# Re-homing the start-up staging of the one-hot tables and reordering the weight preparation around it

A Trainium2 kernel in raw Bass, reviewed for correctness before it was run.

## The reference

~~~python
import numpy as np
import jax
import jax.numpy as jnp
def _softmax(x, axis=-1):
    return jax.nn.softmax(x, axis=axis)
def _gelu(x):
    return jax.nn.gelu(x, approximate=True)
def _silu(x):
    return jax.nn.silu(x)
def _sigmoid(x):
    return jax.nn.sigmoid(x)
def _layernorm(x, axis=-1, eps=1e-05):
    m = jnp.mean(x, axis=axis, keepdims=True)
    v = jnp.var(x, axis=axis, keepdims=True)
    return (x - m) / jnp.sqrt(v + eps)
def _scatter_add(tgt, idx, src, axis=0):
    return tgt.at[idx].add(src)
def _segment_sum(src, seg, n):
    return jax.ops.segment_sum(src, seg, n)
kernel_name = 'mk_dlrm_tower_d1_rec_r8_64daf3'
def setup_inputs(seed: int=0):
    np.random.seed(seed)
    _w = jnp.asarray
    def _rec_inputs():
        import jax
        import jax.numpy as jnp
        _tk = jax.random.key(seed)
        ids = jnp.stack([jax.random.randint(jax.random.fold_in(_tk, 200 + f), (2048,), 0, v, jnp.int32) for f, v in enumerate([12500, 1250, 125000, 1000, 12500, 1000, 1000, 1000, 1000, 1250, 1250, 1000, 12500, 12500, 1250, 1000, 12500, 12500, 1000, 1250, 1000, 12500, 1250, 12500, 1250, 1250])], axis=1)
        tbl_0 = 0.05 * jax.random.normal(jax.random.fold_in(_tk, 500 + 0), (12500, 128), jnp.float32)
        tbl_1 = 0.05 * jax.random.normal(jax.random.fold_in(_tk, 500 + 1), (1250, 128), jnp.float32)
        tbl_2 = 0.05 * jax.random.normal(jax.random.fold_in(_tk, 500 + 2), (125000, 128), jnp.float32)
        tbl_3 = 0.05 * jax.random.normal(jax.random.fold_in(_tk, 500 + 3), (1000, 128), jnp.float32)
        tbl_4 = 0.05 * jax.random.normal(jax.random.fold_in(_tk, 500 + 4), (12500, 128), jnp.float32)
        tbl_5 = 0.05 * jax.random.normal(jax.random.fold_in(_tk, 500 + 5), (1000, 128), jnp.float32)
        tbl_6 = 0.05 * jax.random.normal(jax.random.fold_in(_tk, 500 + 6), (1000, 128), jnp.float32)
        tbl_7 = 0.05 * jax.random.normal(jax.random.fold_in(_tk, 500 + 7), (1000, 128), jnp.float32)
        tbl_8 = 0.05 * jax.random.normal(jax.random.fold_in(_tk, 500 + 8), (1000, 128), jnp.float32)
        tbl_9 = 0.05 * jax.random.normal(jax.random.fold_in(_tk, 500 + 9), (1250, 128), jnp.float32)
        tbl_10 = 0.05 * jax.random.normal(jax.random.fold_in(_tk, 500 + 10), (1250, 128), jnp.float32)
        tbl_11 = 0.05 * jax.random.normal(jax.random.fold_in(_tk, 500 + 11), (1000, 128), jnp.float32)
        tbl_12 = 0.05 * jax.random.normal(jax.random.fold_in(_tk, 500 + 12), (12500, 128), jnp.float32)
        tbl_13 = 0.05 * jax.random.normal(jax.random.fold_in(_tk, 500 + 13), (12500, 128), jnp.float32)
        tbl_14 = 0.05 * jax.random.normal(jax.random.fold_in(_tk, 500 + 14), (1250, 128), jnp.float32)
        tbl_15 = 0.05 * jax.random.normal(jax.random.fold_in(_tk, 500 + 15), (1000, 128), jnp.float32)
        tbl_16 = 0.05 * jax.random.normal(jax.random.fold_in(_tk, 500 + 16), (12500, 128), jnp.float32)
        tbl_17 = 0.05 * jax.random.normal(jax.random.fold_in(_tk, 500 + 17), (12500, 128), jnp.float32)
        tbl_18 = 0.05 * jax.random.normal(jax.random.fold_in(_tk, 500 + 18), (1000, 128), jnp.float32)
        tbl_19 = 0.05 * jax.random.normal(jax.random.fold_in(_tk, 500 + 19), (1250, 128), jnp.float32)
        tbl_20 = 0.05 * jax.random.normal(jax.random.fold_in(_tk, 500 + 20), (1000, 128), jnp.float32)
        tbl_21 = 0.05 * jax.random.normal(jax.random.fold_in(_tk, 500 + 21), (12500, 128), jnp.float32)
        tbl_22 = 0.05 * jax.random.normal(jax.random.fold_in(_tk, 500 + 22), (1250, 128), jnp.float32)
        tbl_23 = 0.05 * jax.random.normal(jax.random.fold_in(_tk, 500 + 23), (12500, 128), jnp.float32)
        tbl_24 = 0.05 * jax.random.normal(jax.random.fold_in(_tk, 500 + 24), (1250, 128), jnp.float32)
        tbl_25 = 0.05 * jax.random.normal(jax.random.fold_in(_tk, 500 + 25), (1250, 128), jnp.float32)
        _rk = jax.random.fold_in(_tk, 7)
        r_dense_output = -0.000520686 + 1.00062 * jax.random.normal(jax.random.fold_in(_rk, 101), (2048, 128), jnp.float32)
        W_top1 = 0.0405887 * jax.random.normal(jax.random.fold_in(_tk, 801), (607, 512), jnp.float32)
        W_top2 = 0.0441942 * jax.random.normal(jax.random.fold_in(_tk, 802), (512, 256), jnp.float32)
        W_top3 = 0.0625 * jax.random.normal(jax.random.fold_in(_tk, 803), (256, 1), jnp.float32)
        b_top1 = jnp.zeros((512,), jnp.float32)
        b_top2 = jnp.zeros((256,), jnp.float32)
        return (r_dense_output, ids, tbl_0, tbl_1, tbl_2, tbl_3, tbl_4, tbl_5, tbl_6, tbl_7, tbl_8, tbl_9, tbl_10, tbl_11, tbl_12, tbl_13, tbl_14, tbl_15, tbl_16, tbl_17, tbl_18, tbl_19, tbl_20, tbl_21, tbl_22, tbl_23, tbl_24, tbl_25, W_top1, b_top1, W_top2, b_top2, W_top3)
    r_dense_output, ids, tbl_0, tbl_1, tbl_2, tbl_3, tbl_4, tbl_5, tbl_6, tbl_7, tbl_8, tbl_9, tbl_10, tbl_11, tbl_12, tbl_13, tbl_14, tbl_15, tbl_16, tbl_17, tbl_18, tbl_19, tbl_20, tbl_21, tbl_22, tbl_23, tbl_24, tbl_25, W_top1, b_top1, W_top2, b_top2, W_top3 = _rec_inputs()
    def _L0_rec_setup():
        import jax, jax.numpy as jnp
        import numpy as np
        B, NUM_SPARSE, D = (2048, 26, 128)
        key = jax.random.key(seed)
        k1, k2 = jax.random.split(key)
        dense_output = jax.random.normal(k1, (B, D), dtype=jnp.float32)
        embeddings = jax.random.normal(k2, (B, NUM_SPARSE, D), dtype=jnp.float32)
        return {'dense_output': dense_output, 'embeddings': embeddings}
    _L0_rec_all = _L0_rec_setup()
    _L0_rec_in = {k: v for k, v in _L0_rec_all.items() if k in ()}
    del _L0_rec_all
    return {'r_dense_output': r_dense_output, 'ids': ids, 'tbl_0': tbl_0, 'tbl_1': tbl_1, 'tbl_2': tbl_2, 'tbl_3': tbl_3, 'tbl_4': tbl_4, 'tbl_5': tbl_5, 'tbl_6': tbl_6, 'tbl_7': tbl_7, 'tbl_8': tbl_8, 'tbl_9': tbl_9, 'tbl_10': tbl_10, 'tbl_11': tbl_11, 'tbl_12': tbl_12, 'tbl_13': tbl_13, 'tbl_14': tbl_14, 'tbl_15': tbl_15, 'tbl_16': tbl_16, 'tbl_17': tbl_17, 'tbl_18': tbl_18, 'tbl_19': tbl_19, 'tbl_20': tbl_20, 'tbl_21': tbl_21, 'tbl_22': tbl_22, 'tbl_23': tbl_23, 'tbl_24': tbl_24, 'tbl_25': tbl_25, 'W_top1': W_top1, 'b_top1': b_top1, 'W_top2': W_top2, 'b_top2': b_top2, 'W_top3': W_top3}
def reference(r_dense_output, ids, tbl_0, tbl_1, tbl_2, tbl_3, tbl_4, tbl_5, tbl_6, tbl_7, tbl_8, tbl_9, tbl_10, tbl_11, tbl_12, tbl_13, tbl_14, tbl_15, tbl_16, tbl_17, tbl_18, tbl_19, tbl_20, tbl_21, tbl_22, tbl_23, tbl_24, tbl_25, W_top1, b_top1, W_top2, b_top2, W_top3):
    import jax
    import jax.numpy as jnp
    def _L0_rec_ref(dense_output, embeddings):
        import jax, jax.numpy as jnp
        import numpy as np
        B, NUM_SPARSE, D = (2048, 26, 128)
        combined = jnp.concatenate([dense_output[:, None, :], embeddings], axis=1)
        interactions = jnp.einsum('bfd,bgd->bfg', combined, combined)
        F = combined.shape[1]
        iu, ju = jnp.triu_indices(F, k=1)
        interactions_flat = interactions[:, iu, ju]
        return jnp.concatenate([dense_output, interactions_flat], axis=1)
    e = jnp.stack([tbl_0[ids[:, 0]], tbl_1[ids[:, 1]], tbl_2[ids[:, 2]], tbl_3[ids[:, 3]], tbl_4[ids[:, 4]], tbl_5[ids[:, 5]], tbl_6[ids[:, 6]], tbl_7[ids[:, 7]], tbl_8[ids[:, 8]], tbl_9[ids[:, 9]], tbl_10[ids[:, 10]], tbl_11[ids[:, 11]], tbl_12[ids[:, 12]], tbl_13[ids[:, 13]], tbl_14[ids[:, 14]], tbl_15[ids[:, 15]], tbl_16[ids[:, 16]], tbl_17[ids[:, 17]], tbl_18[ids[:, 18]], tbl_19[ids[:, 19]], tbl_20[ids[:, 20]], tbl_21[ids[:, 21]], tbl_22[ids[:, 22]], tbl_23[ids[:, 23]], tbl_24[ids[:, 24]], tbl_25[ids[:, 25]]], axis=1)
    z = _L0_rec_ref(r_dense_output, e)
    z = z.reshape(z.shape[0], -1)
    h = jnp.concatenate([z, r_dense_output], axis=1)
    h = jnp.maximum(h @ W_top1 + b_top1, 0.0)
    h = jnp.maximum(h @ W_top2 + b_top2, 0.0)
    y = h @ W_top3
    return y
_drawn_inputs = setup_inputs
def setup_inputs(seed=0):
    import zlib
    import numpy as np
    out = dict(_drawn_inputs(seed))
    spreads = {'b_top1': (0.0, 0.1), 'b_top2': (0.0, 0.1)}
    factors = {}
    for name, (base, spread) in spreads.items():
        noise = np.random.default_rng([zlib.crc32(name.encode()), seed]).standard_normal(out[name].shape)
        drawn = base * np.exp(spread * noise) if base else spread * noise
        out[name] = jnp.asarray(drawn.astype(out[name].dtype))
    for name, factor in factors.items():
        out[name] = (out[name] * factor).astype(out[name].dtype)
    return out
~~~

## The kernel before

This version passed the check below.

~~~python
from contextlib import ExitStack
import concourse.bass as bass
import numpy as np
from concourse import mybir
P = 128
B, D = 2048, 128
TABLES = 26
SLOTS = TABLES + 1
TILES = B // P
PAIR = 2 * P
STEPS = B // PAIR
ONEHOT_TABLES = [3, 5, 6, 7, 8, 11, 15, 18, 20, 1]
ROWS_OF = {3: 1000, 5: 1000, 6: 1000, 7: 1000, 8: 1000, 11: 1000, 15: 1000, 18: 1000, 20: 1000, 1: 1250}
GATHERED = [t for t in range(TABLES) if t not in ONEHOT_TABLES]
ONE, GATH = len(ONEHOT_TABLES), len(GATHERED)
SLOT_TABLES = GATHERED + ONEHOT_TABLES
CHUNK_ROWS = 125
CHUNKS = [ROWS_OF[t] // CHUNK_ROWS for t in ONEHOT_TABLES]
CHUNK_BASE = [sum(CHUNKS[:u]) for u in range(ONE)]
ALL_CHUNKS = sum(CHUNKS)
HALVES = 2
HALF = [c // HALVES for c in CHUNKS]
ONEHOT_BUFFERS = 4
UNIT_HALVES = HALVES * ONE
GROUP = 4
GROUPS = [range(s, s + GROUP) for s in range(0, GATH, GROUP)]
assert GATH % GROUP == 0
NG = len(GROUPS)
FIRST_ONEHOT = 1 + GATH
SPAN = 32
SHARE = P // SPAN
QUADS = P // SHARE
HALF_QUADS = QUADS // 2
SIDE = SLOTS - 1
PAIRS = SLOTS * (SLOTS - 1) // 2
TWOS = SIDE // 2
FILLED = TWOS * (TWOS + 1)
COLUMNS = 3 * P // 2
LANES = 2 * QUADS
H1, H2 = 512, 256
N1 = H1 // P
TURNS = [list(range(m, min(m + 4, TWOS))) for m in range(0, TWOS, 4)]
NT = len(TURNS)
WORK = 3
PAIR_FILLS = [(0, 1), (2,)]
TURN_BANK = [(n + 1) % WORK for n in range(NT)]
PAIR_BANK = [2, 1]
H1_BANK = [0, 1]
H2_BANK = 0
GRAM_BANK = [[2, 0], [2, 1]]
SPLIT_PRODUCTS = [(0, 0), (1, 0), (0, 1)]
AHEAD = 2
IN_EMB_T = 7
TURNS_ACT, TURNS_DVE = [n for n in range(NT) if n % 2 == 0], [n for n in range(NT) if n % 2]
def pair_base(m):
    return m * (m + 1)
def build(nc, dense_t, ids, ids_t, tables, w1, w2, b2, w3, y):
    f32, f32r, f16, i32 = mybir.dt.float32, mybir.dt.float32r, mybir.dt.float16, mybir.dt.int32
    ALU = mybir.AluOpType
    ACT = mybir.ActivationFunctionType
    ids_v = ids.rearrange("(p t) f -> p t f", t=TILES)
    ctx = ExitStack()
    with ctx:
        def sb(name, shape, dt=f32):
            return ctx.enter_context(nc.sbuf_tensor(name, shape, dt))
        def sem(name):
            return ctx.enter_context(nc.semaphore(name))
        emb = sb("emb", [P, 2, GATH, D])
        emb_t = sb("emb_t", [P, 2, P, SPAN])
        ids_sb = sb("ids_sb", [P, 2, TABLES], i32)
        dense_sb = sb("dense_sb", [P, PAIR])
        dense_in = sb("dense_in", [P, 2, PAIR], f32r)
        hi = sb("hi", [CHUNK_ROWS, ALL_CHUNKS, D], f32r)
        lo = sb("lo", [CHUNK_ROWS, ALL_CHUNKS, D], f32r)
        onehot = sb("onehot", [CHUNK_ROWS, ONEHOT_BUFFERS, max(HALF), PAIR], f32r)
        ids_b = sb("ids_b", [P, ONE, PAIR], i32)
        row_i = {c: sb(f"row_i{c}", [P, c], i32) for c in sorted(set(CHUNKS))}
        ident = sb("ident", [P, P])
        gram = sb("gram", [P, SIDE, 2, QUADS])
        pairs_home = sb("pairs", [P, max(SHARE * COLUMNS, max(CHUNKS) * D)])
        pairs = pairs_home[:, 0:SHARE * COLUMNS].rearrange("l (j c) -> l j c", j=SHARE)
        top_in = sb("top_in", [P, 4, 2, PAIR], f32r)
        w1_sb = [sb(f"w1_{part}", [P, 4, H1], f32r) for part in ("hi", "lo")]
        w2_sb = [sb(f"w2_{part}", [P, N1, H2], f32r) for part in ("hi", "lo")]
        w1_twice = sb("w1_twice", [P, H1])
        w3_sb = sb("w3_sb", [P, H2])
        b2_sb = sb("b2_sb", [P, H2])
        h2 = sb("h2", [P, 2, H2])
        y_pair = sb("y_pair", [P, 2])
        y_sb = sb("y_sb", [P, 2 * AHEAD + TILES])
        pairs_in = [top_in[:, 1:4, a, :] for a in range(2)]
        h1_in = [[top_in[:, k, a, :] for k in (1, 2, 0, 3)] for a in range(2)]
        gram_row = gram[:, :, :, :].rearrange("p g t q -> p (g t q)")
        pairs_row = pairs_home[:, :]
        w1_dense = h2[:, :, :].rearrange("p a n -> p (a n)")
        w1_raw = gram_row[:, 0:3 * H1].rearrange("p (k n) -> p k n", k=3)
        w2_raw = pairs_row[:, 0:N1 * H2].rearrange("p (k n) -> p k n", k=N1)
        whole = CHUNKS[0] * D
        homes = [emb_t[:, :, :, :].rearrange("p t s f -> p (t s f)")[:, k * whole:(k + 1) * whole] for k in range(IN_EMB_T)]
        homes += [emb[:, 1, :, :].rearrange("p s d -> p (s d)")[:, k * whole:(k + 1) * whole] for k in range(2)]
        homes.append(pairs_row)
        raw = [home[0:CHUNK_ROWS, 0:c * D].rearrange("p (c d) -> p c d", c=c) for home, c in zip(homes, CHUNKS)]
        rows_ps = ctx.enter_context(nc.psum_tensor("rows_ps", [P, 2, PAIR], f32))
        oh_ps = [ctx.enter_context(nc.psum_tensor(f"oh_ps{k}", [P, 2, PAIR], f32)) for k in range(2)]
        tr_ps = [ctx.enter_context(nc.psum_tensor(f"tr_ps{k}", [P, GROUP, P], f32)) for k in range(2)]
        row_f = {c: rows_ps[:, k, 0:c] for k, c in enumerate(row_i)}
        work_ps = [ctx.enter_context(nc.psum_tensor(f"work_ps{k}", [P, 4 * P], f32)) for k in range(WORK)]
        ids_ready = [sem(f"ids_ready{i}") for i in range(2)]
        gathered = [[sem(f"gathered{i}_{g}") for g in range(NG)] for i in range(2)]
        table_ready = [sem(f"table_ready{u}") for u in range(ONE)]
        ids_b_ready = [sem(f"ids_b_ready{k}") for k in range(ONE // 2)]
        dense_ready = sem("dense_ready")
        w1_ready = sem("w1_ready")
        w1_dense_ready = sem("w1_dense_ready")
        w2_ready = sem("w2_ready")
        vectors_ready = sem("vectors_ready")
        zeroed = sem("zeroed")
        consts_made = sem("consts_made")
        rows_made = sem("rows_made")
        pads_made = sem("pads_made")
        columns_made = sem("columns_made")
        hi_made = sem("hi_made")
        lo_made = sem("lo_made")
        w1_summed = sem("w1_summed")
        w_hi_made = sem("w_hi_made")
        w_lo_made = sem("w_lo_made")
        onehot_ready = sem("onehot_ready")
        onehot_used = sem("onehot_used")
        onehot_moved = sem("onehot_moved")
        transposed = sem("transposed")
        slots_moved = sem("slots_moved")
        dense_put = sem("dense_put")
        gram_ready = sem("gram_ready")
        gram_moved = sem("gram_moved")
        turned = sem("turned")
        pairs_act = sem("pairs_act")
        pairs_dve = sem("pairs_dve")
        pairs_turned = sem("pairs_turned")
        dense_hi_made = sem("dense_hi_made")
        dense_lo_made = sem("dense_lo_made")
        pairs_hi_made = sem("pairs_hi_made")
        pairs_lo_made = sem("pairs_lo_made")
        h1_ready = sem("h1_ready")
        h1_hi_made = sem("h1_hi_made")
        h1_lo_made = sem("h1_lo_made")
        h2_ready = sem("h2_ready")
        h2_biased = sem("h2_biased")
        h2_folded = sem("h2_folded")
        y_made = sem("y_made")
        y_stored = sem("y_stored")
        gather_begun, turn_begun = sem("gather_begun"), sem("turn_begun")
        LAST = STEPS - 1
        def turned_pairs(f):
            n = len(PAIR_FILLS[f])
            return work_ps[PAIR_BANK[f]][:, 0:n * PAIR].rearrange("k (j a q) -> k a j q", a=n, j=SHARE)
        def h1_parts(f):
            return [top_in[:, 1:3, a, :] if f == 0 else top_in[:, 0:4:3, a, :] for a in range(2)]
        block = ctx.enter_context(nc.Block())
        @block.sync
        def _(sp):
            def load_ids(tile, i):
                sp.dma_start(ids_sb[:, i:i + 1, :], ids_v[:, bass.ds(tile, 1), :]).then_inc(ids_ready[i], 16)
            def load_table(u):
                table = tables[ONEHOT_TABLES[u]].rearrange("(p c) d -> p c d", c=CHUNKS[u])
                for rows in (slice(0, 112), slice(112, CHUNK_ROWS)):
                    sp.dma_start(raw[u][rows, :, :], table[rows, :, :]).then_inc(table_ready[u], 16)
            def spread_ids(b, k):
                sp.dma_start(ids_b[:, 2 * k:2 * k + 2, :], ids_t[bass.ds(b, 1), 2 * k:2 * k + 2, :].to_broadcast([P, 2, PAIR]))\
                  .then_inc(ids_b_ready[k], 16)
            def load_dense(b):
                sp.dma_start(dense_sb[:, :], dense_t[:, bass.ds(b * PAIR, PAIR)]).then_inc(dense_ready, 16)
            load_ids(0, 0)
            for u in range(ONE):
                load_table(u)
                if u == 3:
                    load_ids(1, 1)
                if u % 2 and u + 1 < ONE:
                    spread_ids(0, (u + 1) // 2)
            load_dense(0)
            sp.dma_start(w1_raw, w1[D:D + 3 * P, :].rearrange("(k p) n -> p k n", p=P)).then_inc(w1_ready, 16)
            sp.dma_start(w1_dense, w1[0:D, :]).then_inc(w1_dense_ready, 16)
            sp.dma_start(w1_twice[:, :], w1[D + 3 * P:D + 3 * P + D, :]).then_inc(w1_dense_ready, 16)
            sp.dma_start(b2_sb[:, :], b2.rearrange("(a n) -> a n", a=1).to_broadcast([P, H2])).then_inc(vectors_ready, 16)
            sp.dma_start(w3_sb[:, :], w3.rearrange("(a n) o -> a (n o)", a=1).to_broadcast([P, H2]))\
              .then_inc(vectors_ready, 16)
            sp.wait_ge(lo_made, ONE)
            sp.dma_start(w2_raw, w2.rearrange("(k p) n -> p k n", p=P)).then_inc(w2_ready, 16)
            with sp.Fori(1, STEPS) as b:
                for k in range(2):
                    sp.wait_ge(onehot_ready, b * UNIT_HALVES + ((2 * k + 2) * HALVES - UNIT_HALVES))
                    spread_ids(b, k)
                for g in range(NG):
                    sp.wait_ge(gathered[0][g], b * (16 * GROUP))
                load_ids(b * 2, 0)
                for k in range(2, ONE // 2):
                    sp.wait_ge(onehot_ready, b * UNIT_HALVES + ((2 * k + 2) * HALVES - UNIT_HALVES))
                    spread_ids(b, k)
                for g in range(NG):
                    sp.wait_ge(gathered[1][g], b * (16 * GROUP))
                load_ids(b * 2 + 1, 1)
                sp.wait_ge(dense_put, b)
                sp.wait_ge(dense_lo_made, b)
                load_dense(b)
            sp.wait_ge(y_made, STEPS + 1)
            sp.dma_start(y.rearrange("(p t) o -> p (t o)", t=TILES), y_sb[:, 2 * AHEAD:]).then_inc(y_stored, 16)
            sp.wait_ge(y_stored, 16)
        @block.gpsimd
        def _(pool):
            pool.memset(ident[:, :], 0.0).then_inc(zeroed, 1)
            for c in row_i:
                pool.iota(row_i[c][:, :], pattern=[[1, c]], base=0, channel_multiplier=c).then_inc(consts_made, 1)
            pool.wait_ge(zeroed, 1)
            pool.affine_select(out=ident[:, :], in_=ident[:, :], compare_op=ALU.not_equal, fill=1.0, base=0,
                               pattern=[[-1, P]], channel_multiplier=1).then_inc(consts_made, 1)
            def gather(i, g):
                for s in GROUPS[g]:
                    t = GATHERED[s]
                    pool.indirect_dma_start(
                        emb[:, i, s, :], None, tables[t],
                        bass.IndirectOffsetOnAxis(ap=ids_sb[:, i, t:t + 1], axis=0),
                    ).then_inc(gathered[i][g], 16)
            for i in range(2):
                pool.wait_ge(ids_ready[i], 16)
                for g in range(NG):
                    if i == 1 and g % 2 == 0:
                        pool.wait_ge(lo_made, IN_EMB_T + g // 2 + 1)
                        pool.sem_inc(gather_begun, 1)
                    gather(i, g)
            with pool.Fori(1, STEPS) as b:
                for i in range(2):
                    pool.wait_ge(ids_ready[i], b * 16 + 16)
                    for g in range(NG):
                        if g % 2 == 0:
                            pool.wait_ge(transposed, b * (2 * NG) + (i * NG + g + 2 - 2 * NG))
                            pool.sem_inc(gather_begun, 1)
                        gather(i, g)
        @block.scalar
        def _(act):
            act.dma_start(ids_b[:, 0:2, :], ids_t[0:1, 0:2, :].to_broadcast([P, 2, PAIR])).then_inc(ids_b_ready[0], 16)
            def table_hi(u):
                place = slice(CHUNK_BASE[u], CHUNK_BASE[u] + CHUNKS[u])
                act.wait_ge(table_ready[u], 32)
                act.activation(hi[:, place, :], raw[u], ACT.Copy).then_inc(hi_made, 1)
            def take_onehot(b, u):
                act.wait_ge(onehot_used, b * UNIT_HALVES + HALVES * (u + 1))
                act.activation(emb_t[:, :, :, FIRST_ONEHOT + u],
                               oh_ps[u % 2][:, 0, :].rearrange("d (t p) -> d t p", t=2), ACT.Copy)\
                   .then_inc(onehot_moved, 1)
            def put_dense(b):
                act.wait_ge(dense_ready, b * 16 + 16)
                act.activation(emb_t[:, :, :, 0], dense_sb[:, :].rearrange("d (t p) -> d t p", t=2), ACT.Copy)\
                   .then_inc(dense_put, 1)
            def dense_hi(b):
                act.activation(dense_in[:, 0, :], dense_sb[:, :], ACT.Copy).then_inc(dense_hi_made, 1)
            def take_slots(b, i, g):
                act.wait_ge(transposed, b * (2 * NG) + (i * NG + g + 1))
                act.activation(emb_t[:, i, :, 1 + GROUP * g:1 + GROUP * (g + 1)],
                               tr_ps[g % 2][:, :, :].rearrange("d f p -> d p f"), ACT.Copy).then_inc(slots_moved, 1)
            def take_gram(b, i, u):
                act.wait_ge(gram_ready, b * 4 + (2 * i + u + 1))
                act.activation(gram[:, :, i, u * HALF_QUADS:(u + 1) * HALF_QUADS],
                               work_ps[GRAM_BANK[i][u]].rearrange("r (q g) -> r g q", g=SPAN)[:, 0:SIDE, :], ACT.Copy)\
                   .then_inc(gram_moved, 1)
            def take_turn(b, n):
                act.wait_ge(turned, b * NT + (n + 1))
                for k, m in enumerate(TURNS[n]):
                    last = act.activation(
                        pairs[:, :, pair_base(m):pair_base(m + 1)],
                        work_ps[TURN_BANK[n]][:, k * P:(k + 1) * P].rearrange("l (j f) -> l j f", j=SHARE)[:, :, 0:2 * m + 2],
                        ACT.Copy)
                last.then_inc(pairs_act, 1)
            def pairs_hi(b, f):
                act.wait_ge(pairs_turned, b * 2 + (f + 1))
                ks = PAIR_FILLS[f]
                act.activation(pairs_in[0][:, ks[0]:ks[-1] + 1, :].rearrange("k a (q j) -> k a q j", j=SHARE),
                               turned_pairs(f).rearrange("k a j q -> k a q j"), ACT.Copy).then_inc(pairs_hi_made, 1)
            def relu_hi(b, f):
                act.wait_ge(h1_ready, b * 2 + (f + 1))
                act.activation(h1_parts(f)[0], work_ps[H1_BANK[f]].rearrange("p (a n) -> p a n", a=2), ACT.Relu)\
                   .then_inc(h1_hi_made, 1)
            for u in range(IN_EMB_T):
                table_hi(u)
            act.wait_ge(lo_made, IN_EMB_T)
            for u in range(ONE):
                if u + IN_EMB_T < ONE:
                    table_hi(u + IN_EMB_T)
                take_onehot(0, u)
                if u == 0:
                    take_slots(0, 0, 0)
                    take_slots(0, 0, 1)
                if u == 1:
                    take_slots(0, 0, 2)
                    take_slots(0, 0, 3)
                if u == 3:
                    act.wait_ge(w1_ready, 16)
                    act.activation(w1_sb[0][:, 0:3, :], w1_raw, ACT.Copy).then_inc(w_hi_made, 1)
                if u == 7:
                    act.wait_ge(pads_made, 1)
                    put_dense(0)
                    dense_hi(0)
                    take_slots(0, 1, 0)
                    take_slots(0, 1, 1)
                if u == 8:
                    take_slots(0, 1, 2)
                    take_slots(0, 1, 3)
            act.wait_ge(w_lo_made, 1)
            for i in range(2):
                for u in range(2):
                    take_gram(0, i, u)
            act.wait_ge(w1_summed, 1)
            act.activation(w1_sb[0][:, 3, :], w1_dense, ACT.Copy).then_inc(w_hi_made, 1)
            act.wait_ge(w2_ready, 16)
            act.activation(w2_sb[0][:, :, :], w2_raw, ACT.Copy).then_inc(w_hi_made, 1)
            act.wait_ge(columns_made, 2)
            with act.Fori(1, STEPS) as b:
                take_onehot(b, 0)
                take_slots(b, 0, 0)
                take_slots(b, 0, 1)
                take_onehot(b, 1)
                take_slots(b, 0, 2)
                take_slots(b, 0, 3)
                put_dense(b)
                take_onehot(b, 2)
                take_turn(b - 1, 0)
                take_onehot(b, 3)
                take_turn(b - 1, 2)
                take_onehot(b, 4)
                take_onehot(b, 5)
                for f in range(2):
                    pairs_hi(b - 1, f)
                take_onehot(b, 6)
                take_onehot(b, 7)
                take_slots(b, 1, 0)
                take_slots(b, 1, 1)
                take_onehot(b, 8)
                take_slots(b, 1, 2)
                take_slots(b, 1, 3)
                relu_hi(b - 1, 0)
                take_onehot(b, 9)
                relu_hi(b - 1, 1)
                dense_hi(b)
                for i in range(2):
                    for u in range(2):
                        take_gram(b, i, u)
            for n in TURNS_ACT:
                take_turn(LAST, n)
            for f in range(2):
                pairs_hi(LAST, f)
            for f in range(2):
                relu_hi(LAST, f)
        @block.vector
        def _(dve):
            dve.wait_ge(consts_made, len(row_i) + 1)
            for c in row_i:
                last = dve.tensor_copy(row_f[c], row_i[c][:, :])
            last.then_inc(rows_made, 1)
            dve.wait_ge(rows_made, 1)
            def make_onehot(b, u, s):
                n = HALVES * u + s
                h = HALF[u]
                if s == 0 and u % 2 == 0:
                    dve.wait_ge(ids_b_ready[u // 2], b * 16 + 16)
                if not (isinstance(b, int) and b * UNIT_HALVES + n < ONEHOT_BUFFERS):
                    dve.wait_ge(onehot_used, b * UNIT_HALVES + (n + 1 - ONEHOT_BUFFERS))
                dve.tensor_tensor(
                    onehot[:, n % ONEHOT_BUFFERS, 0:h, :],
                    ids_b[0:CHUNK_ROWS, u, :].unsqueeze(1).to_broadcast([CHUNK_ROWS, h, PAIR]),
                    row_f[CHUNKS[u]][0:CHUNK_ROWS, s * h:(s + 1) * h].unsqueeze(2).to_broadcast([CHUNK_ROWS, h, PAIR]),
                    ALU.is_equal).then_inc(onehot_ready, 1)
            def make_table(b, u):
                for s in range(HALVES):
                    make_onehot(b, u, s)
            def table_lo(u):
                place = slice(CHUNK_BASE[u], CHUNK_BASE[u] + CHUNKS[u])
                dve.wait_ge(hi_made, u + 1)
                dve.tensor_tensor(lo[:, place, :], raw[u], hi[:, place, :].bitcast(f32), ALU.subtract)\
                   .then_inc(lo_made, 1)
            def dense_lo(b):
                dve.wait_ge(dense_hi_made, b + 1)
                dve.tensor_tensor(dense_in[:, 1, :], dense_sb[:, :], dense_in[:, 0, :].bitcast(f32),
                                  ALU.subtract).then_inc(dense_lo_made, 1)
            def take_turn(b, n):
                dve.wait_ge(turned, b * NT + (n + 1))
                for k, m in enumerate(TURNS[n]):
                    last = dve.tensor_copy(
                        pairs[:, :, pair_base(m):pair_base(m + 1)],
                        work_ps[TURN_BANK[n]][:, k * P:(k + 1) * P].rearrange("l (j f) -> l j f", j=SHARE)[:, :, 0:2 * m + 2])
                last.then_inc(pairs_dve, 1)
            def pairs_lo(b, f):
                dve.wait_ge(pairs_hi_made, b * 2 + (f + 1))
                ks = PAIR_FILLS[f]
                hi_part, lo_part = (pairs_in[a][:, ks[0]:ks[-1] + 1, :].rearrange("k a (q j) -> k a q j", j=SHARE)
                                    for a in range(2))
                dve.tensor_tensor(lo_part, turned_pairs(f).rearrange("k a j q -> k a q j"), hi_part.bitcast(f32),
                                  ALU.subtract).then_inc(pairs_lo_made, 1)
            def relu_lo(b, f):
                dve.wait_ge(h1_hi_made, b * 2 + (f + 1))
                hi_part, lo_part = h1_parts(f)
                dve.scalar_tensor_tensor(lo_part, work_ps[H1_BANK[f]].rearrange("p (a n) -> p a n", a=2), 0.0,
                                         hi_part.bitcast(f32), ALU.max, ALU.subtract).then_inc(h1_lo_made, 1)
            def last_layer(b):
                dve.wait_ge(h2_ready, b + 1)
                dve.wait_ge(y_made, b + 1)
                dve.tensor_tensor(h2[:, :, :], work_ps[H2_BANK].rearrange("p (t n) -> p t n", t=2),
                                  b2_sb[:, :].unsqueeze(1).to_broadcast([P, 2, H2]), ALU.add).then_inc(h2_biased, 1)
                dve.wait_ge(h2_biased, b + 2)
                for t in range(2):
                    dve.scalar_tensor_tensor(h2[:, t, :], h2[:, t, :], 0.0, w3_sb[:, :], ALU.max, ALU.mult,
                                             accum_out=y_pair[:, t:t + 1]).then_inc(h2_folded, 1)
                dve.wait_ge(h2_folded, b * 2 + 2)
                dve.tensor_copy(y_sb[:, bass.ds(b * 2 + 2 * AHEAD, 2)], y_pair[:, :]).then_inc(y_made, 1)
            def first_onehot(u):
                dve.wait_ge(lo_made, u + 1)
                make_table(0, u)
            for u in range(IN_EMB_T):
                table_lo(u)
                if u < 2:
                    first_onehot(u)
            for u in range(2, ONE):
                first_onehot(u)
                if u - 2 + IN_EMB_T < ONE:
                    table_lo(u - 2 + IN_EMB_T)
                if u == 6:
                    dve.wait_ge(w_hi_made, 1)
                    dve.tensor_tensor(w1_sb[1][:, 0:3, :], w1_raw, w1_sb[0][:, 0:3, :].bitcast(f32),
                                      ALU.subtract).then_inc(w_lo_made, 1)
                if u == 7:
                    dve.memset(emb_t[:, :, :, SLOTS:SPAN], 0.0).then_inc(pads_made, 1)
            make_table(1, 0)
            dve.wait_ge(w1_dense_ready, 2 * 16)
            dve.tensor_tensor(w1_dense, w1_dense, w1_twice[:, :], ALU.add).then_inc(w1_summed, 1)
            make_table(1, 1)
            dense_lo(0)
            dve.wait_ge(w_hi_made, 2)
            dve.wait_ge(w1_summed, 1)
            dve.tensor_tensor(w1_sb[1][:, 3, :], w1_dense, w1_sb[0][:, 3, :].bitcast(f32), ALU.subtract)\
               .then_inc(w_lo_made, 1)
            dve.wait_ge(w_hi_made, 3)
            dve.tensor_tensor(w2_sb[1][:, :, :], w2_raw, w2_sb[0][:, :, :].bitcast(f32), ALU.subtract)\
               .then_inc(w_lo_made, 1)
            dve.wait_ge(w_lo_made, 3)
            dve.memset(pairs[:, :, FILLED:FILLED + 1], 1.0).then_inc(columns_made, 1)
            dve.memset(pairs[:, :, FILLED + 1:COLUMNS], 0.0).then_inc(columns_made, 1)
            dve.wait_ge(columns_made, 2)
            dve.wait_ge(vectors_ready, 2 * 16)
            dve.sem_inc(y_made, 1)
            with dve.Fori(1, STEPS) as b:
                make_table(b, 2)
                make_table(b, 3)
                take_turn(b - 1, 1)
                make_table(b, 4)
                take_turn(b - 1, 3)
                make_table(b, 5)
                with dve.If(b > 1):
                    last_layer(b - 2)
                make_table(b, 6)
                make_table(b, 7)
                for f in range(2):
                    pairs_lo(b - 1, f)
                make_table(b, 8)
                make_table(b, 9)
                relu_lo(b - 1, 0)
                with dve.If(b < LAST):
                    make_table(b + 1, 0)
                relu_lo(b - 1, 1)
                dense_lo(b)
                with dve.If(b < LAST):
                    make_table(b + 1, 1)
            for n in TURNS_DVE:
                take_turn(LAST, n)
            last_layer(LAST - 1)
            for f in range(2):
                pairs_lo(LAST, f)
            for f in range(2):
                relu_lo(LAST, f)
            last_layer(LAST)
        @block.tensor
        def _(pe):
            pe.wait_ge(consts_made, len(row_i) + 1)
            pe.sem_inc(onehot_moved, AHEAD)
            pe.sem_inc(slots_moved, AHEAD)
            pe.sem_inc(pairs_lo_made, AHEAD)
            pe.sem_inc(h1_lo_made, 2 * AHEAD)
            pe.sem_inc(pairs_act, AHEAD)
            pe.sem_inc(h2_biased, 1)
            def unit(b, u):
                pe.wait_ge(onehot_moved, b * ONE + (u - 1 + AHEAD))
                for s in range(HALVES):
                    pe.wait_ge(onehot_ready, b * UNIT_HALVES + (HALVES * u + s + 1))
                    for c in range(HALF[u]):
                        chunk = s * HALF[u] + c
                        for part in (hi, lo):
                            mm = pe.matmul(oh_ps[u % 2][:, 0, :], part[:, CHUNK_BASE[u] + chunk, :],
                                           onehot[:, (HALVES * u + s) % ONEHOT_BUFFERS, c, :],
                                           start=chunk == 0 and part is hi, stop=chunk == CHUNKS[u] - 1 and part is lo)
                    mm.then_inc(onehot_used, 1)
            def transposes(b, i, g):
                pe.wait_ge(gathered[i][g], b * (16 * GROUP) + 16 * GROUP)
                n = i * NG + g
                pe.wait_ge(slots_moved, b * (2 * NG) + (n - 1 + AHEAD))
                for k, s in enumerate(GROUPS[g]):
                    t = pe.transpose(tr_ps[g % 2][:, k, :], emb[:, i, s, :], ident[:, :])
                t.then_inc(transposed, 1)
            def gram_products(b, i, u):
                if (i, u) == (0, 0):
                    pe.wait_ge(onehot_moved, b * ONE + (ONE + AHEAD))
                    pe.wait_ge(dense_put, b + 1)
                    pe.wait_ge(slots_moved, b * (2 * NG) + (2 * NG + AHEAD))
                    pe.wait_ge(pairs_lo_made, b * 2 + (AHEAD - 1))
                if (i, u) == (0, 1):
                    pe.wait_ge(h1_lo_made, b * 2 + (2 * AHEAD - 1))
                if (i, u) == (1, 0):
                    pe.wait_ge(gram_moved, b * 4 + 1)
                if (i, u) == (1, 1):
                    pe.wait_ge(h1_lo_made, b * 2 + 2 * AHEAD)
                for q in range(HALF_QUADS):
                    for j in range(SHARE):
                        sample = (u * HALF_QUADS + q) * SHARE + j
                        mm = pe.matmul(work_ps[GRAM_BANK[i][u]][j * SPAN:(j + 1) * SPAN, q * SPAN:q * SPAN + SIDE],
                                       emb_t[:, i, sample, :], emb_t[:, i, sample, 1:SLOTS], start=True, stop=True)
                mm.then_inc(gram_ready, 1)
            def turn(b, n):
                if n == 0:
                    pe.wait_ge(gram_moved, b * 4 + 4)
                if n >= WORK:
                    pe.wait_ge(pairs_act, b * len(TURNS_ACT) + (TURNS_ACT.index(n - WORK) + 1 + AHEAD))
                if n in (0, WORK):
                    pe.sem_inc(turn_begun, 1)
                for k, m in enumerate(TURNS[n]):
                    t = pe.transpose(work_ps[TURN_BANK[n]][:, k * P:(k + 1) * P],
                                     gram[:, 2 * m:2 * m + 2, :, :].rearrange("f a t q -> f (a t q)"), ident[:, :])
                t.then_inc(turned, 1)
            def turn_pairs(b):
                pe.wait_ge(pairs_act, b * len(TURNS_ACT) + (len(TURNS_ACT) + AHEAD))
                pe.wait_ge(pairs_dve, b * len(TURNS_DVE) + len(TURNS_DVE))
                pe.sem_inc(turn_begun, 1)
                for j in range(SHARE):
                    t = pe.transpose(work_ps[PAIR_BANK[0]][:, j * P:(j + 1) * P], pairs[:, j, 0:P], ident[:, :])
                t.then_inc(pairs_turned, 1)
                for j in range(SHARE):
                    col = slice(j * LANES, (j + 1) * LANES)
                    pe.transpose(work_ps[PAIR_BANK[1]][0:LANES, col], pairs[0:LANES, j, P:COLUMNS], ident[0:LANES, 0:LANES])
                for j in range(SHARE):
                    col = slice(j * LANES, (j + 1) * LANES)
                    t = pe.matmul(work_ps[PAIR_BANK[1]][LANES:P, col], pairs[:, j, P:COLUMNS], ident[:, LANES:P],
                                  start=True, stop=True)
                t.then_inc(pairs_turned, 1)
            def h1_out(n):
                return work_ps[H1_BANK[n // 2]][:, (n % 2) * PAIR:(n % 2 + 1) * PAIR]
            def first(b, f):
                whole = [(3, n) for n in (0, 1)] + [(k, n) for k in range(3) for n in (0, 1)]
                halves = [(k, n) for k in range(2) for n in (2, 3)] + [(k, n) for k in (3, 2) for n in (2, 3)]
                order = (whole, halves)[f]
                if f == 0:
                    pe.wait_ge(dense_lo_made, b + 1)
                    pe.wait_ge(h2_biased, b + 1)
                for k, n in order:
                    if f == 0 and n == 0 and k in (0, 1):
                        pe.wait_ge(pairs_lo_made, b * 2 + (k + 1 + AHEAD))
                    for w, x in SPLIT_PRODUCTS:
                        mm = pe.matmul(h1_out(n), w1_sb[w][:, k, n * P:(n + 1) * P],
                                       dense_in[:, x, :] if k == 3 else pairs_in[x][:, k, :],
                                       start=(k, n, w, x) == (*order[0], 0, 0),
                                       stop=(k, n, w, x) == (*order[-1], *SPLIT_PRODUCTS[-1]))
                    if f == 1 and (k, n) in ((1, 3), order[-1]):
                        mm.then_inc(h1_ready, 1)
            def second(b):
                for t in range(2):
                    for k in range(N1):
                        if t == 0 and k % 2 == 0:
                            pe.wait_ge(h1_lo_made, b * 2 + (k // 2 + 1 + 2 * AHEAD))
                        for w, x in SPLIT_PRODUCTS:
                            mm = pe.matmul(work_ps[H2_BANK][:, t * H2:(t + 1) * H2], h1_in[x][k][:, t * P:(t + 1) * P],
                                           w2_sb[w][:, k, :], start=k == 0 and (w, x) == (0, 0),
                                           stop=k == N1 - 1 and (w, x) == SPLIT_PRODUCTS[-1])
                mm.then_inc(h2_ready, 1)
            with pe.Fori(0, STEPS) as b:
                unit(b, 0)
                transposes(b, 0, 0)
                transposes(b, 0, 1)
                unit(b, 1)
                transposes(b, 0, 2)
                transposes(b, 0, 3)
                unit(b, 2)
                with pe.If(b > 0):
                    turn(b - 1, 0)
                    turn(b - 1, 1)
                unit(b, 3)
                with pe.If(b > 0):
                    turn(b - 1, 2)
                    turn(b - 1, 3)
                unit(b, 4)
                with pe.If(b > 1):
                    pe.wait_ge(pairs_act, b * len(TURNS_ACT) + AHEAD)
                    second(b - 2)
                unit(b, 5)
                with pe.If(b > 0):
                    turn_pairs(b - 1)
                unit(b, 6)
                unit(b, 7)
                transposes(b, 1, 0)
                transposes(b, 1, 1)
                unit(b, 8)
                transposes(b, 1, 2)
                transposes(b, 1, 3)
                with pe.If(b > 0):
                    first(b - 1, 0)
                unit(b, 9)
                with pe.If(b > 0):
                    first(b - 1, 1)
                for i in range(2):
                    for u in range(2):
                        gram_products(b, i, u)
            for n in range(NT):
                turn(LAST, n)
            pe.wait_ge(pairs_act, STEPS * len(TURNS_ACT) + AHEAD)
            second(LAST - 1)
            turn_pairs(LAST)
            for f in range(2):
                first(LAST, f)
            second(LAST)
def kernel(**inputs):
    import concourse.bacc as bacc
    from concourse.bass_utils import run_bass_kernel_spmd
    nc = bacc.Bacc("TRN2", target_bir_lowering=False, num_devices=1, dynamic_dma_scratch_size=8192)
    arrays = {}
    def give(name, a):
        a = np.ascontiguousarray(a)
        arrays[name] = a
        return nc.dram_tensor(name, a.shape, mybir.dt.from_np(a.dtype), kind="ExternalInput").ap()
    ids = np.asarray(inputs["ids"])
    w1 = np.asarray(inputs["W_top1"])
    slot_feature = [0] + [1 + t for t in SLOT_TABLES]
    blank = np.zeros((1, H1), w1.dtype)
    bias = np.asarray(inputs["b_top1"])[None]
    def weights(a, c):
        if c >= FILLED:
            return bias if c == FILLED and a == 0 else blank
        m = next(m for m in range(TWOS) if c < pair_base(m + 1))
        f, g = c - pair_base(m), 2 * m + 1 + a
        if f >= g:
            return blank
        i, j = sorted((slot_feature[f], slot_feature[g]))
        row = D + i * SLOTS - i * (i + 1) // 2 + j - i - 1
        return w1[row:row + 1]
    places = [(0, c) for c in range(P)] + [(1, c) for c in range(P)]
    places += [(a, c) for a in range(2) for c in range(P, COLUMNS)]
    w1 = np.concatenate([w1[:D]] + [weights(a, c) for a, c in places] + [w1[D + PAIRS:]])
    ids_t = ids[:, ONEHOT_TABLES].reshape(P, STEPS, 2, ONE).transpose(1, 3, 2, 0).reshape(STEPS, ONE, PAIR)
    dense_t = np.asarray(inputs["r_dense_output"]).reshape(P, TILES, D).transpose(2, 1, 0).reshape(D, B)
    args = [give("dense_t", dense_t), give("ids", ids), give("ids_t", ids_t)]
    args.append([give(f"table{t}", inputs[f"tbl_{t}"]) for t in range(TABLES)])
    args += [give("w1", w1), give("w2", inputs["W_top2"]),
             give("b2", inputs["b_top2"]), give("w3", inputs["W_top3"])]
    y = nc.dram_tensor("y", (B, 1), mybir.dt.float32, kind="ExternalOutput").ap()
    build(nc, *args, y)
    r = run_bass_kernel_spmd(nc, [arrays], core_ids=[0])
    return r.results[0]["y"]
~~~

## The change

The change shortens the start-up by staging only five raw tables in buffers of their own: two in the second half of `emb` and three in `emb_t`. The other five tables take turns in the space of `gram` and `pairs`. The second tile's gathers can then begin after two tables are split, and `emb_t` is free after five. The dense weights, the pad columns and the dense split move earlier, and `w1_raw` is loaded once the last table has left `gram`.

~~~diff
--- before.py
+++ after.py
@@ -49,9 +49,10 @@
 H2_BANK = 0
 GRAM_BANK = [[2, 0], [2, 1]]
 SPLIT_PRODUCTS = [(0, 0), (1, 0), (0, 1)]
 AHEAD = 2
-IN_EMB_T = 7
+IN_EMB, IN_EMB_T = 2, 3
+OWN_HOMES = IN_EMB + IN_EMB_T
 TURNS_ACT, TURNS_DVE = [n for n in range(NT) if n % 2 == 0], [n for n in range(NT) if n % 2]
 def pair_base(m):
     return m * (m + 1)
 def build(nc, dense_t, ids, ids_t, tables, w1, w2, b2, w3, y):
@@ -95,11 +96,11 @@
         w1_dense = h2[:, :, :].rearrange("p a n -> p (a n)")
         w1_raw = gram_row[:, 0:3 * H1].rearrange("p (k n) -> p k n", k=3)
         w2_raw = pairs_row[:, 0:N1 * H2].rearrange("p (k n) -> p k n", k=N1)
         whole = CHUNKS[0] * D
-        homes = [emb_t[:, :, :, :].rearrange("p t s f -> p (t s f)")[:, k * whole:(k + 1) * whole] for k in range(IN_EMB_T)]
-        homes += [emb[:, 1, :, :].rearrange("p s d -> p (s d)")[:, k * whole:(k + 1) * whole] for k in range(2)]
-        homes.append(pairs_row)
+        homes = [emb[:, 1, :, :].rearrange("p s d -> p (s d)")[:, k * whole:(k + 1) * whole] for k in range(IN_EMB)]
+        homes += [emb_t[:, :, :, :].rearrange("p t s f -> p (t s f)")[:, k * whole:(k + 1) * whole] for k in range(IN_EMB_T)]
+        homes += [(gram_row, pairs_row)[k % 2] for k in range(ONE - OWN_HOMES)]
         raw = [home[0:CHUNK_ROWS, 0:c * D].rearrange("p (c d) -> p c d", c=c) for home, c in zip(homes, CHUNKS)]
         rows_ps = ctx.enter_context(nc.psum_tensor("rows_ps", [P, 2, PAIR], f32))
         oh_ps = [ctx.enter_context(nc.psum_tensor(f"oh_ps{k}", [P, 2, PAIR], f32)) for k in range(2)]
         tr_ps = [ctx.enter_context(nc.psum_tensor(f"tr_ps{k}", [P, GROUP, P], f32)) for k in range(2)]
@@ -170,21 +171,24 @@
             def load_dense(b):
                 sp.dma_start(dense_sb[:, :], dense_t[:, bass.ds(b * PAIR, PAIR)]).then_inc(dense_ready, 16)
             load_ids(0, 0)
             for u in range(ONE):
+                if u >= OWN_HOMES + 2:
+                    sp.wait_ge(lo_made, u - 1)
                 load_table(u)
-                if u == 3:
+                if u == 2:
                     load_ids(1, 1)
                 if u % 2 and u + 1 < ONE:
                     spread_ids(0, (u + 1) // 2)
-            load_dense(0)
-            sp.dma_start(w1_raw, w1[D:D + 3 * P, :].rearrange("(k p) n -> p k n", p=P)).then_inc(w1_ready, 16)
-            sp.dma_start(w1_dense, w1[0:D, :]).then_inc(w1_dense_ready, 16)
-            sp.dma_start(w1_twice[:, :], w1[D + 3 * P:D + 3 * P + D, :]).then_inc(w1_dense_ready, 16)
+                if u + 1 == OWN_HOMES + 2:
+                    load_dense(0)
+                    sp.dma_start(w1_dense, w1[0:D, :]).then_inc(w1_dense_ready, 16)
+                    sp.dma_start(w1_twice[:, :], w1[D + 3 * P:D + 3 * P + D, :]).then_inc(w1_dense_ready, 16)
             sp.dma_start(b2_sb[:, :], b2.rearrange("(a n) -> a n", a=1).to_broadcast([P, H2])).then_inc(vectors_ready, 16)
             sp.dma_start(w3_sb[:, :], w3.rearrange("(a n) o -> a (n o)", a=1).to_broadcast([P, H2]))\
               .then_inc(vectors_ready, 16)
             sp.wait_ge(lo_made, ONE)
+            sp.dma_start(w1_raw, w1[D:D + 3 * P, :].rearrange("(k p) n -> p k n", p=P)).then_inc(w1_ready, 16)
             sp.dma_start(w2_raw, w2.rearrange("(k p) n -> p k n", p=P)).then_inc(w2_ready, 16)
             with sp.Fori(1, STEPS) as b:
                 for k in range(2):
                     sp.wait_ge(onehot_ready, b * UNIT_HALVES + ((2 * k + 2) * HALVES - UNIT_HALVES))
@@ -220,12 +224,12 @@
                         bass.IndirectOffsetOnAxis(ap=ids_sb[:, i, t:t + 1], axis=0),
                     ).then_inc(gathered[i][g], 16)
             for i in range(2):
                 pool.wait_ge(ids_ready[i], 16)
+                if i == 1:
+                    pool.wait_ge(lo_made, IN_EMB)
+                    pool.sem_inc(gather_begun, 1)
                 for g in range(NG):
-                    if i == 1 and g % 2 == 0:
-                        pool.wait_ge(lo_made, IN_EMB_T + g // 2 + 1)
-                        pool.sem_inc(gather_begun, 1)
                     gather(i, g)
             with pool.Fori(1, STEPS) as b:
                 for i in range(2):
                     pool.wait_ge(ids_ready[i], b * 16 + 16)
@@ -277,41 +281,43 @@
             def relu_hi(b, f):
                 act.wait_ge(h1_ready, b * 2 + (f + 1))
                 act.activation(h1_parts(f)[0], work_ps[H1_BANK[f]].rearrange("p (a n) -> p a n", a=2), ACT.Relu)\
                    .then_inc(h1_hi_made, 1)
-            for u in range(IN_EMB_T):
+            for u in range(OWN_HOMES):
                 table_hi(u)
-            act.wait_ge(lo_made, IN_EMB_T)
+            act.wait_ge(lo_made, OWN_HOMES)
             for u in range(ONE):
-                if u + IN_EMB_T < ONE:
-                    table_hi(u + IN_EMB_T)
                 take_onehot(0, u)
+                if 1 <= u and u - 1 + OWN_HOMES < ONE:
+                    table_hi(u - 1 + OWN_HOMES)
                 if u == 0:
                     take_slots(0, 0, 0)
                     take_slots(0, 0, 1)
                 if u == 1:
                     take_slots(0, 0, 2)
                     take_slots(0, 0, 3)
-                if u == 3:
-                    act.wait_ge(w1_ready, 16)
-                    act.activation(w1_sb[0][:, 0:3, :], w1_raw, ACT.Copy).then_inc(w_hi_made, 1)
-                if u == 7:
+                if u == 5:
                     act.wait_ge(pads_made, 1)
                     put_dense(0)
                     dense_hi(0)
+                if u == 6:
+                    act.wait_ge(w1_summed, 1)
+                    act.activation(w1_sb[0][:, 3, :], w1_dense, ACT.Copy).then_inc(w_hi_made, 1)
+                if u == 7:
                     take_slots(0, 1, 0)
                     take_slots(0, 1, 1)
                 if u == 8:
+                    act.wait_ge(w1_ready, 16)
+                    act.activation(w1_sb[0][:, 0:3, :], w1_raw, ACT.Copy).then_inc(w_hi_made, 1)
                     take_slots(0, 1, 2)
                     take_slots(0, 1, 3)
-            act.wait_ge(w_lo_made, 1)
-            for i in range(2):
-                for u in range(2):
-                    take_gram(0, i, u)
-            act.wait_ge(w1_summed, 1)
-            act.activation(w1_sb[0][:, 3, :], w1_dense, ACT.Copy).then_inc(w_hi_made, 1)
+            act.wait_ge(w_lo_made, 2)
+            take_gram(0, 0, 0)
             act.wait_ge(w2_ready, 16)
             act.activation(w2_sb[0][:, :, :], w2_raw, ACT.Copy).then_inc(w_hi_made, 1)
+            take_gram(0, 0, 1)
+            take_gram(0, 1, 0)
+            take_gram(0, 1, 1)
             act.wait_ge(columns_made, 2)
             with act.Fori(1, STEPS) as b:
                 take_onehot(b, 0)
                 take_slots(b, 0, 0)
@@ -411,31 +417,31 @@
                 dve.tensor_copy(y_sb[:, bass.ds(b * 2 + 2 * AHEAD, 2)], y_pair[:, :]).then_inc(y_made, 1)
             def first_onehot(u):
                 dve.wait_ge(lo_made, u + 1)
                 make_table(0, u)
-            for u in range(IN_EMB_T):
+            for u in range(OWN_HOMES):
                 table_lo(u)
                 if u < 2:
                     first_onehot(u)
+            dve.memset(emb_t[:, :, :, SLOTS:SPAN], 0.0).then_inc(pads_made, 1)
             for u in range(2, ONE):
                 first_onehot(u)
-                if u - 2 + IN_EMB_T < ONE:
-                    table_lo(u - 2 + IN_EMB_T)
-                if u == 6:
+                if 3 <= u and u - 3 + OWN_HOMES < ONE:
+                    table_lo(u - 3 + OWN_HOMES)
+                if u == 5:
+                    dve.wait_ge(w1_dense_ready, 2 * 16)
+                    dve.tensor_tensor(w1_dense, w1_dense, w1_twice[:, :], ALU.add).then_inc(w1_summed, 1)
+                if u == 8:
+                    dense_lo(0)
                     dve.wait_ge(w_hi_made, 1)
-                    dve.tensor_tensor(w1_sb[1][:, 0:3, :], w1_raw, w1_sb[0][:, 0:3, :].bitcast(f32),
-                                      ALU.subtract).then_inc(w_lo_made, 1)
-                if u == 7:
-                    dve.memset(emb_t[:, :, :, SLOTS:SPAN], 0.0).then_inc(pads_made, 1)
+                    dve.wait_ge(w1_summed, 1)
+                    dve.tensor_tensor(w1_sb[1][:, 3, :], w1_dense, w1_sb[0][:, 3, :].bitcast(f32), ALU.subtract)\
+                       .then_inc(w_lo_made, 1)
+            dve.wait_ge(w_hi_made, 2)
+            dve.tensor_tensor(w1_sb[1][:, 0:3, :], w1_raw, w1_sb[0][:, 0:3, :].bitcast(f32), ALU.subtract)\
+               .then_inc(w_lo_made, 1)
             make_table(1, 0)
-            dve.wait_ge(w1_dense_ready, 2 * 16)
-            dve.tensor_tensor(w1_dense, w1_dense, w1_twice[:, :], ALU.add).then_inc(w1_summed, 1)
             make_table(1, 1)
-            dense_lo(0)
-            dve.wait_ge(w_hi_made, 2)
-            dve.wait_ge(w1_summed, 1)
-            dve.tensor_tensor(w1_sb[1][:, 3, :], w1_dense, w1_sb[0][:, 3, :].bitcast(f32), ALU.subtract)\
-               .then_inc(w_lo_made, 1)
             dve.wait_ge(w_hi_made, 3)
             dve.tensor_tensor(w2_sb[1][:, :, :], w2_raw, w2_sb[0][:, :, :].bitcast(f32), ALU.subtract)\
                .then_inc(w_lo_made, 1)
             dve.wait_ge(w_lo_made, 3)
~~~

## The check

The check is the build for the chip, then a run in the instruction-level simulator with its race detector on. The run must end, and the outputs must be finite and agree with the reference within bounds. The ways it can end:

A. it passes
B. a data race: two accesses to the same memory (SBUF, PSUM or DRAM) that nothing orders, a PSUM bank conflict among them
C. a semaphore race: a wait that different increments can meet, or an increment or clear that is not ordered with a wait and can change what the wait sees
D. deadlock or hang: instructions wait on each other for ever, whether the build finds the cycle, the simulator stops, or the run times out
E. NaN or inf turns up in an output or on the way
F. wrong values: finite, but they differ from the reference by more than the check allows
G. a read of memory that was never written or still holds another tile's data, or an access out of bounds
H. the build refuses the kernel: no space, an operand or instruction that the hardware rules do not allow, or a check of the builder such as low-precision accumulation
I. the chip stops the program with an error

## The review, before the run

**Staging homes.** `emb[:, 1]` holds 2048 words, which is two homes of 1024. Three homes take words 0 to 3071 of `emb_t`. Tables 5, 7 and 9 use `gram_row` (1664 words; table 9 needs 1280). Tables 6 and 8 use `pairs_row` (1280 words; 1024 needed). `homes` has ten entries, so the zip drops nothing.

**Reuse of gram and pairs.** SP runs `sp.wait_ge(lo_made, u - 1)` for u = 7, 8, 9, which means counts 6, 7, 8. These cover tables 5, 6 and 7, exactly the previous tenants. Each lo waits on `hi_made`, so ACT's reads are covered too. `w1_raw` and `w2_raw` follow `sp.wait_ge(lo_made, ONE)`. Safe.

**Gathers into emb[:, 1].** Pool waits for `lo_made` 2, and both tenants are then read. `gather_begun` has no waiter. Safe.

**Progress.**
- DVE makes lo 5..9 in trips u = 3..7. ACT makes hi 5..9 in trips u = 1..5.
- Table 7's load needs lo 5 (DVE trip 3), which needs hi 5 (ACT trip 1, after unit 1). ACT's hi 7 in trip 3 needs only unit 3, whose one-hots precede lo 5 on DVE.
- Table 8 needs lo 6, and table 9 needs lo 7. Every edge points backwards.
- `spread_ids(0, 4)` sits behind `lo_made` 6 and is needed only at u = 8.
- `w1_dense_ready` reaches 32 from DMAs issued before SP's first new wait. `w1_ready` at ACT u = 8 needs lo 9 from DVE u = 7.
- `make_table(1, 1)` needs `onehot_used` 20, which is unit 9, and that has no later dependency.

No cycle found.

**Weight semaphores.** `w_hi_made` now counts dense, then the three pair blocks, then w2. `w_lo_made` counts in the same order. DVE waits for 1, 2, 3 in step. ACT's `act.wait_ge(w_lo_made, 2)` covers both readers of `w1_raw` before `take_gram` overwrites it. PE reaches `first(0, 0)` after `pairs_dve`, whose DVE increments follow the `w_lo_made` 3 wait. Safe.

**Dense path.** `dense_hi(0)` precedes `dense_lo(0)`, and the reload waits for `dense_put` and `dense_lo_made`. PE reads the pads after `dense_put`, which follows `pads_made`. Safe.

**Pad memset: the place that deserves the least trust.** `dve.memset(emb_t[:, :, :, SLOTS:SPAN], 0.0)` now stands directly after the loop that ends in `table_lo(4)`. Tables 2, 3 and 4 live in `emb_t` words 0 to 3071. The memset writes words 27..31 of every 32, so it overwrites bytes that those three subtractions read.

ACT's reads are covered, because `table_lo(4)` waits for `hi_made` 5. DVE's own reads are not: its last self-wait is `lo_made` 2, in `first_onehot(1)`. Nothing waits for `lo_made` 3, 4 or 5 before the memset.

In the old position, `first_onehot(7)` had just waited for `lo_made` 8, which covered all seven tenants of `emb_t`. The move drops that guard.

On the engine itself the reads of an earlier streaming instruction should precede a later one's writes, so correct values are likely. The Trainium skill's VectorE page says the drain between Vector instructions is not a visibility fence, though what it measures is read-after-write. The question is whether the detector accepts program order alone for write-after-read.

The existing code never relies on that order. `dve.wait_ge(w_lo_made, 3)` stands before the memset over `w2_raw`'s home, and `dve.wait_ge(y_made, b + 1)` stands before `y_pair` is rewritten. `dve.wait_ge(lo_made, OWN_HOMES)` before the pad memset would close the gap.

**Numerics, build, PSUM.** Arithmetic, allocations, weight layout and bank use are unchanged. `gram` and `pairs` are fully rewritten before PE reads them.

Chances: A 41%, B 49%, C 2%, D 3%, E 1%, F 1%, G 1%, H 1%, I 1%.

Forecast: B

## The result

The version failed with a data race.

~~~text
RaceCondition: Single-core race (core 0)
WRITE(emb_t) without proper synchronization with prior op READ(emb_t) which is DVE instruction #9, but this WRITE is only synchronized with DVE instructions through #6.
Prior Instruction I-660 : DVE TensorTensor wait:S[hi_made]>=3 out=[dt.float32r@lo_set+2048:[[10496, 125], [1, 1024]]] in=[dt.float32@emb_t_set:[[8192, 125], [1, 1024]], dt.float32@hi_set+2048:[[10496, 125], [1, 1024]]] op=AluOpType.subtract  update:S[lo_made]++1
Current Instruction I-665 : DVE Memset out=[dt.float32@emb_t_set+27:[[8192, 128], [32, 256], [1, 5]]] mode=Const constant=0  update:S[pads_made]++1
~~~

## The repair

A later version passed the same check. Against the failing version:

~~~diff
--- before.py
+++ after.py
@@ -422,12 +422,12 @@
                 table_lo(u)
                 if u < 2:
                     first_onehot(u)
-            dve.memset(emb_t[:, :, :, SLOTS:SPAN], 0.0).then_inc(pads_made, 1)
             for u in range(2, ONE):
                 first_onehot(u)
                 if 3 <= u and u - 3 + OWN_HOMES < ONE:
                     table_lo(u - 3 + OWN_HOMES)
                 if u == 5:
+                    dve.memset(emb_t[:, :, :, SLOTS:SPAN], 0.0).then_inc(pads_made, 1)
                     dve.wait_ge(w1_dense_ready, 2 * 16)
                     dve.tensor_tensor(w1_dense, w1_dense, w1_twice[:, :], ALU.add).then_inc(w1_summed, 1)
                 if u == 8:
~~~

## Which parts matter

Each of these was run through the same check:

- only the part of the repair at lines 425 to 425 (from `dve.memset(emb_t[:, :, :, SLOTS:SPAN], 0.0).then_inc(pads_made, 1)`) of the failing version: deadlocked ("DeadlockException: Deadlock detected! / simulate(): machine quiescent with 6 timeline(s) still parked — deadlock: /   core 0 I-1330: parked on SemWait { wait: SyncWait { sync_type: semaphore, id: 142, ant_name: Some("onehot_moved"), wait_mode: sem_ge_reg, wait_value: None, wait_reg: Some("PE_tmp_1326") }, receive_overhead_ns: 12 }")
- only the part of the repair at lines 431 to 431 (from `dve.wait_ge(w1_dense_ready, 2 * 16)`) of the failing version: failed with a data race, as before

## Why

**The fault.** The change moves `dve.memset(emb_t[:, :, :, SLOTS:SPAN], 0.0).then_inc(pads_made, 1)` to the line directly after the loop that ends with `table_lo(4)`. With `IN_EMB, IN_EMB_T = 2, 3`, tables 2, 3 and 4 are staged in words 0 to 3071 of each `emb_t` row. The memset writes words 27 to 31 of every 32, so it overwrites bytes that the subtractions in `table_lo(2)`, `table_lo(3)` and `table_lo(4)` read through `raw[u]`.

**The arithmetic of the message.** Counting Vector instructions and leaving out waits:
- Two `tensor_copy` for `row_f` (there are two distinct chunk counts, 8 and 10): #1 and #2.
- `table_lo(0)`: #3. Its two one-hots: #4 and #5.
- `table_lo(1)`: #6. Its two one-hots: #7 and #8.
- `table_lo(2)`: #9. Then `table_lo(3)`, `table_lo(4)` and the memset.

Instruction #9 is therefore `table_lo(2)`. The printed operands agree: the wait is `S[hi_made]>=3`, the output offset 2048 is 16 chunks of 128, and the input is the first 1024 words of `emb_t`.

The last wait of DVE on its own progress is `dve.wait_ge(lo_made, u + 1)` in `first_onehot(1)`. That is a count of 2, which proves the end of `table_lo(1)`, or #6. The first four one-hots skip the `onehot_used` wait. The later waits on `hi_made` say only that ACT has finished, and at that point ACT has waited on nothing from DVE. Hence "only synchronized with DVE instructions through #6".

In the version before, the memset followed `first_onehot(7)`. Its wait for `lo_made` 8 covered all seven tenants of `emb_t`.

**The repair.** It has two lines, a deletion and an insertion, and both are needed. In its new place the memset follows `first_onehot(5)`, which waits for `lo_made` 6. All increments of `lo_made` come from the DVE subtractions in table order, so 6 proves tables 0 to 5 done, the three tenants of `emb_t` among them. This is a real ordering by a semaphore, so it cures the fault and does not merely hide it.

**The runs of parts.**
- Insertion alone leaves the early memset in place, and the race stays as before.
- Deletion alone leaves no increment of `pads_made`. In ACT's order, trip `u == 5` holds `act.wait_ge(pads_made, 1)` after `take_onehot(0, 5)` and before `take_onehot(0, 6)`. No instruction holds that increment any more, so ACT stops there with `onehot_moved` at 2 + 6 = 8. In PE's order, `unit(b, 8)` with b = 0 comes after units 0 to 7 and asks for 8 - 1 + 2 = 9, so PE waits for ACT for ever. That agrees with the park on `onehot_moved` in the message, which does not print the value.

**Not settled.** The message names one pair of instructions. By the count, tables 3 and 4 are equally unguarded, but no run names them. Whether the values would have come out wrong is not shown. Placing the memset after `first_onehot(4)`, or putting `dve.wait_ge(lo_made, OWN_HOMES)` before it, should also order it; both are not run.

## On a chip

Harm on a chip is not shown. The Trainium skill's VectorE page says the drain between Vector instructions does not make a same-engine read-after-write safe, but it measures nothing about a later write over an earlier read, which is the case here. Two whole subtractions stand between `table_lo(2)` and the memset, but none between `table_lo(4)` and the memset; if a write did overtake a read, the low part of some table rows would be wrong.

## The review in hindsight

The review was right and named the exact line. The deciding step was to list the tenants of `emb_t` under the new homes and then look for DVE's last wait on itself: "Nothing waits for `lo_made` 3, 4 or 5 before the memset." It also separated ACT's reads, which `hi_made` 5 covers, from DVE's own, which nothing covers. Its comparison with the old position, where `lo_made` 8 was the guard, shows how the move lost it.

It still gave a pass 41%, because it left open whether the detector takes program order on one engine as ordering for a write after a read. It leaned the right way by noting that the existing code waits on `w_lo_made` and `y_made` in similar places. The result settles that question for this pair.

The wait it proposed, `dve.wait_ge(lo_made, OWN_HOMES)`, should also order the memset after the three reads, but it was not run.

## What to carry to other kernels

When an instruction moves earlier, list the waits it used to follow and ask which of them guarded its operands by accident. A wait inside a helper such as `first_onehot` can be the only thing that orders an unrelated write.

Count the engine's own instructions too. Here the check did not accept program order on one engine for a later write over an earlier read, so look for a semaphore wait that proves the read is done. A wait on another engine's progress does not prove it unless that engine had itself waited for the read: `act.wait_ge(lo_made, OWN_HOMES)` does cover ACT's own reads, because each subtraction on DVE waits on `hi_made`, while DVE's waits for `hi_made` 1 to 5, before the failing memset, cover none of DVE's reads.
